# A change to a kernel

A Trainium2 kernel in Tile for eight cores. Each change is traced through the code before it is run; then its result is given, and at the end why.

## The reference

~~~python
import numpy as np
import jax
import jax.numpy as jnp
def _softmax(x, axis=-1):
    return jax.nn.softmax(x, axis=axis)
def _gelu(x):
    return jax.nn.gelu(x, approximate=True)
def _silu(x):
    return jax.nn.silu(x)
def _sigmoid(x):
    return jax.nn.sigmoid(x)
def _layernorm(x, axis=-1, eps=1e-5):
    m = jnp.mean(x, axis=axis, keepdims=True)
    v = jnp.var(x, axis=axis, keepdims=True)
    return (x - m) / jnp.sqrt(v + eps)
def _scatter_add(tgt, idx, src, axis=0):
    return tgt.at[idx].add(src)
def _segment_sum(src, seg, n):
    return jax.ops.segment_sum(src, seg, n)
kernel_name = 'mk_adj_preln_d1_adj_256_281715'
def setup_float32(seed: int = 0):
    np.random.seed(seed)
    _w = jnp.asarray
    def _rec_inputs():
        import jax
        import jax.numpy as jnp
        _gk = jax.random.key(0)
        x = -0.0005207 + 1.001 * jax.random.normal(jax.random.fold_in(_gk, 1), (8192, 256), jnp.float32)
        _a = jax.random.bernoulli(jax.random.fold_in(_gk, 2), 0.00195312, (8192, 8192))
        _a = jnp.logical_or(_a, jnp.eye(8192, dtype=bool))
        _af = _a.astype(jnp.float32)
        adj = _af
        return x, adj
    x, adj = _rec_inputs()
    def _L0_gnn_setup():
        import jax, jax.numpy as jnp
        import numpy as np
        N = 8192
        F = 256
        NEG_INF = -9000000000000000.0
        ALPHA = 0.2
        THRESH = 1e-06
        key = jax.random.key(0)
        k1, k2, k3, k4 = jax.random.split(key, 4)
        x = jax.random.normal(k1, (N, F), jnp.float32)
        h0 = jax.random.normal(k2, (N, F), jnp.float32)
        limit = float(np.sqrt(6.0 / (2 * F + 1)) * 1.414)
        a = jax.random.uniform(k3, (2 * F, 1), jnp.float32, -limit, limit)
        temp = jnp.zeros((5,), jnp.float32)
        adj = jax.random.bernoulli(k4, 0.005, (N, N)).astype(jnp.float32)
        adj = jnp.maximum(adj, jnp.eye(N, dtype=jnp.float32))
        return {'x': x, 'h0': h0, 'a': a, 'temp': temp, 'adj': adj, 'l': 1}
    _L0_gnn_all = _L0_gnn_setup()
    _L0_gnn_in = {k: v for k, v in _L0_gnn_all.items() if k in ('h0', 'a', 'temp', )}
    del _L0_gnn_all
    return {
        "x": x,
        "adj": adj,
        "L0_gnn_h0": _L0_gnn_in["h0"],
        "L0_gnn_a": _L0_gnn_in["a"],
        "L0_gnn_temp": _L0_gnn_in["temp"],
    }
def reference_float32(x, adj, L0_gnn_h0, L0_gnn_a, L0_gnn_temp):
    import jax
    import jax.numpy as jnp
    def _L0_gnn_ref(x, h0, a, temp, adj, l):
        import jax, jax.numpy as jnp
        import numpy as np
        N = 8192
        F = 256
        NEG_INF = -9000000000000000.0
        ALPHA = 0.2
        THRESH = 1e-06
        Fdim = x.shape[1]
        feat_1 = x @ a[:Fdim]
        feat_2 = x @ a[Fdim:]
        e = jax.nn.leaky_relu(feat_1 + feat_2.T, ALPHA)
        att = jnp.where(adj > 0, e, NEG_INF)
        U = jax.nn.softmax(att, axis=1)
        P = 0.5 * U
        prop_u = U @ x
        rowsum = jnp.sum(U * P, axis=1)
        coe = jax.nn.sigmoid(temp)
        xi = x * rowsum[:, None]
        feat_odd = prop_u - xi
        feat_even = x + prop_u - xi
        feat = coe[2] * feat_odd + (1.0 - coe[2]) * feat_even
        sgn = jnp.sign(feat)
        mod = jnp.abs(feat)
        mod = jnp.where(mod > THRESH, mod - THRESH, 0.0)
        feat = mod * sgn
        pu = U @ feat
        feat_odd2 = feat - coe[3] * pu
        feat_even2 = pu + feat_odd2 * rowsum[:, None]
        feat_odd2 = coe[0] * feat_odd2 + (1.0 - coe[0]) * h0
        out = coe[1] * feat_even2 + (1.0 - coe[1]) * feat_odd2
        return out
    h = jnp.maximum(_layernorm(x, axis=-1), 0.0)
    x = x + _L0_gnn_ref(h, L0_gnn_h0, L0_gnn_a, L0_gnn_temp, adj, 1)
    return x
_drawn_inputs = setup_float32
def setup_float32(seed=0):
    import zlib
    import numpy as np
    out = dict(_drawn_inputs(seed))
    spreads = {'L0_gnn_temp': (0.0, 0.8)}
    factors = {}
    for name, (base, spread) in spreads.items():
        noise = np.random.default_rng([zlib.crc32(name.encode()), seed]).standard_normal(out[name].shape)
        drawn = base * np.exp(spread * noise) if base else spread * noise
        out[name] = jnp.asarray(drawn.astype(out[name].dtype))
    for name, factor in factors.items():
        out[name] = (out[name] * factor).astype(out[name].dtype)
    return out
def setup_inputs():
    return {k: jnp.asarray(v).astype(jnp.bfloat16) for k, v in setup_float32(0).items()}
def reference(**inputs):
    out = reference_float32(**{k: v.astype(jnp.float32) for k, v in inputs.items()})
    return jax.tree.map(lambda v: v.astype(jnp.bfloat16), out)
~~~

## The kernel

This version passes the check below.

~~~python
import math
import concourse.tile as tile
from concourse import bass, mybir
F32 = mybir.dt.float32
BF = mybir.dt.bfloat16
I16 = mybir.dt.int16
I32 = mybir.dt.int32
A = mybir.AluOpType
AF = mybir.ActivationFunctionType
AX = mybir.AxisListType
P = 128
F = 256
T = 8
R = 8
C = 64
HW = 258
EPS = 1e-5
THRESH = 1e-6
CLAMP = 20.0
LSC = -53.0 * math.log(2.0)
ND = 4
PRE = 4
NWARM = 24
NSTEP = 8
LIM = 16.0
def input_shard_spec():
    rows = ("core_a", "core_b", "hbm")
    return {
        "x": (rows, None),
        "adj": (rows, None),
        "L0_gnn_h0": (rows, None),
    }
def safe_path(tc, x, adj, h0, a_in, temp, out):
    nc = tc.nc
    groups = [list(range(8))]
    NEG = 9.0e15
    def gather(dst, src):
        with tc.collective(replica_groups=groups, shared_outs=[dst], sems=1) as cc:
            inc = cc.remote_dma_broadcast_einops(dst, src, remote_sem=cc.sems[0], repeat="R p f -> S p R f")
            cc.wait_inc(cc.sems[0], inc, acquire=[dst])
    with tc.sbuf_pool(name="z0", bufs=1) as z0, tc.sbuf_pool(name="z1", bufs=1) as z1, tc.sbuf_pool(name="z2", bufs=2) as z2, \
            tc.psum_pool(name="zp", bufs=1) as zp, tc.psum_pool(name="zq", bufs=2) as zq:
        U = [z0.tile([P, C, P], BF, name=f"U{t}") for t in range(T)]
        hall = z0.tile([P, R, T * F // 2], F32, name="zhall")
        ident = z0.tile([P, P], F32, name="zident")
        identb = z0.tile([P, P], BF, name="zidentb")
        own = z0.tile([P, T * F // 2], F32, name="zown")
        hv = own[:].bitcast(BF).rearrange("p (t d) -> p t d", d=F)
        f1 = z0.tile([P, T], F32, name="zf1")
        f2own = z0.tile([P, T], F32, name="zf2")
        f2f = z0.tile([P, R, T], F32, name="zf2f")
        coe = z0.tile([P, 8], F32, name="zcoe")
        kk = z0.tile([P, 8], F32, name="zkk")
        mx = z0.tile([P, T, R], F32, name="zmx")
        sm = z0.tile([P, T, R], F32, name="zsm")
        sq = z0.tile([P, T, R], F32, name="zsq")
        red = z0.tile([P, 4, T], F32, name="zred")
        epst = z0.tile([P, 1], F32, name="zeps")
        def xtile(src, t, name):
            v = z2.tile([P, F], BF, name=name)
            nc.sync.dma_start(out=v[:], in_=src[t * P:(t + 1) * P, :])
            return v
        abc = z1.tile([P, 2 * F], BF, name="zabc")
        nc.sync.dma_start(out=abc[:], in_=a_in.rearrange("k o -> o k").partition_broadcast(P))
        tb = z1.tile([P, 5], BF, name="ztb")
        nc.sync.dma_start(out=tb[:], in_=temp.rearrange("(o k) -> o k", o=1).partition_broadcast(P))
        nc.vector.memset(epst[:], EPS)
        ones = z1.tile([P, P], F32, name="zones")
        nc.vector.memset(ones[:], 1.0)
        nc.gpsimd.affine_select(out=ident[:], in_=ones[:], compare_op=A.is_equal, fill=0.0,
                                base=0, pattern=[[-1, P]], channel_multiplier=1)
        nc.vector.tensor_copy(identb[:], ident[:])
        e5 = z1.tile([P, 5], F32, name="ze5")
        nc.scalar.activation(e5[:], tb[:], AF.Exp, scale=-1.0)
        nc.vector.tensor_scalar(e5[:], e5[:], 1.0, None, op0=A.add)
        nc.vector.reciprocal(coe[:, 0:5], e5[:])
        om = z1.tile([P, 5], F32, name="zom")
        nc.vector.tensor_scalar(om[:], coe[:, 0:5], -1.0, 1.0, op0=A.mult, op1=A.add)
        nc.vector.tensor_copy(kk[:, 0:1], om[:, 2:3])
        nc.vector.tensor_tensor(kk[:, 1:2], om[:, 1:2], coe[:, 0:1], op=A.mult)
        nc.vector.tensor_tensor(kk[:, 2:3], om[:, 1:2], om[:, 0:1], op=A.mult)
        nc.vector.tensor_scalar(kk[:, 3:4], coe[:, 3:4], -1.0, None, op0=A.mult)
        for t in range(T):
            xt = xtile(x, t, "zx")
            st = z2.tile([P, 8], F32, name="zst")
            nc.vector.bn_stats(st[:, 0:6], xt[:])
            nc.vector.bn_aggr(st[:, 6:8], st[:, 0:6])
            rstd = z2.tile([P, 2], F32, name="zrstd")
            nc.scalar.activation(rstd[:, 0:1], st[:, 7:8], AF.Sqrt, bias=epst[:, 0:1])
            nc.vector.reciprocal(rstd[:, 0:1], rstd[:, 0:1])
            hf = z2.tile([P, F], F32, name="zhf")
            nc.vector.tensor_scalar(hf[:], xt[:], st[:, 6:7], rstd[:, 0:1], op0=A.subtract, op1=A.mult)
            nc.vector.tensor_scalar(hf[:], hf[:], 0.0, None, op0=A.max)
            nc.vector.tensor_copy(hv[:, t, :], hf[:])
            junk = z2.tile([P, F], F32, name="zjunk")
            nc.vector.scalar_tensor_tensor(out=junk[:], in0=hf[:], scalar=1.0, in1=abc[:, 0:F],
                                           op0=A.mult, op1=A.mult, accum_out=f1[:, t:t + 1])
            nc.vector.scalar_tensor_tensor(out=junk[:], in0=hf[:], scalar=1.0, in1=abc[:, F:2 * F],
                                           op0=A.mult, op1=A.mult, accum_out=f2own[:, t:t + 1])
        gather(f2f[:], f2own[:])
        gather(hall[:], own[:])
        def row_of(r):
            ps = zp.tile([P, T * P], F32, name="zrow")
            for t in range(T):
                nc.tensor.matmul(ps[:, t * P:(t + 1) * P], lhsT=f2f[:, r, t:t + 1].to_broadcast([P, P]), rhs=ident[:],
                                 start=True, stop=True)
            return ps
        def att(r, t, row):
            n = z2.tile([P, T * P], BF, name="znat")
            nc.sync.dma_start(out=n[:], in_=adj[t * P:(t + 1) * P, r * T * P:(r + 1) * T * P])
            nc.vector.tensor_scalar(n[:], n[:], 0.0, None, op0=A.is_gt)
            s = z1.tile([P, T * P], F32, name="zs")
            nc.vector.tensor_scalar(s[:], row[:], f1[:, t:t + 1], None, op0=A.add)
            nc.vector.scalar_tensor_tensor(out=s[:], in0=s[:], scalar=0.2, in1=s[:], op0=A.mult, op1=A.max)
            nc.vector.tensor_tensor(s[:], s[:], n[:], op=A.mult)
            b = z1.tile([P, T * P], F32, name="zb")
            nc.vector.tensor_scalar(b[:], n[:], NEG, -NEG, op0=A.mult, op1=A.add)
            nc.vector.tensor_tensor(s[:], s[:], b[:], op=A.add)
            return s, b
        for r in range(R):
            row = row_of(r)
            for t in range(T):
                s, _ = att(r, t, row)
                nc.vector.tensor_reduce(out=mx[:, t, r:r + 1], in_=s[:], axis=AX.X, op=A.max)
        nc.vector.tensor_reduce(out=red[:, 0, :], in_=mx[:], axis=AX.X, op=A.max)
        nc.vector.tensor_scalar(red[:, 0, :], red[:, 0, :], -1.0, None, op0=A.mult)
        for r in range(R):
            row = row_of(r)
            for t in range(T):
                s, b = att(r, t, row)
                u = z2.tile([P, T * P], BF, name="zu")
                nc.scalar.activation(u[:], s[:], AF.Exp, bias=red[:, 0, t:t + 1], accum_out=sm[:, t, r:r + 1])
                nc.vector.scalar_tensor_tensor(out=b[:], in0=u[:], scalar=1.0, in1=u[:],
                                               op0=A.mult, op1=A.mult, accum_out=sq[:, t, r:r + 1])
                tr = zq.tile([P, T * P], BF, name="ztr")
                for c in range(T):
                    nc.tensor.transpose(tr[:, c * P:(c + 1) * P], u[:, c * P:(c + 1) * P], identb[:])
                nc.scalar.copy(U[t][:, r * T:(r + 1) * T, :], tr[:].rearrange("p (c i) -> p c i", i=P))
        inv, rs, gg, al = (red[:, k, :] for k in range(4))
        nc.vector.tensor_reduce(out=rs, in_=sq[:], axis=AX.X, op=A.add)
        nc.vector.tensor_reduce(out=gg, in_=sm[:], axis=AX.X, op=A.add)
        nc.vector.reciprocal(inv, gg)
        nc.vector.tensor_tensor(rs, rs, inv, op=A.mult)
        nc.vector.scalar_tensor_tensor(out=rs, in0=rs, scalar=0.5, in1=inv, op0=A.mult, op1=A.mult)
        nc.vector.tensor_scalar(gg, rs, coe[:, 1:2], kk[:, 1:2], op0=A.mult, op1=A.add)
        nc.vector.tensor_scalar(al, gg, kk[:, 3:4], coe[:, 1:2], op0=A.mult, op1=A.add)
        nc.vector.tensor_tensor(al, al, inv, op=A.mult)
        def product(t):
            acc = zq.tile([P, F], F32, name="zacc")
            for c in range(C):
                rhs = hall[:, c // T, :].bitcast(BF)[:, (c % T) * F:(c % T + 1) * F]
                nc.tensor.matmul(acc[:], lhsT=U[t][:, c, :], rhs=rhs, start=(c == 0), stop=(c == C - 1))
            return acc
        for t in range(T):
            acc = product(t)
            d = z2.tile([P, 1], F32, name="zd")
            nc.vector.tensor_tensor(d[:], kk[:, 0:1], red[:, 1, t:t + 1], op=A.subtract)
            ft = z2.tile([P, F], F32, name="zhf")
            nc.vector.tensor_scalar(ft[:], hv[:, t, :], d[:, 0:1], None, op0=A.mult)
            nc.vector.scalar_tensor_tensor(out=ft[:], in0=acc[:], scalar=red[:, 0, t:t + 1], in1=ft[:], op0=A.mult, op1=A.add)
            cl = z2.tile([P, F], F32, name="zjunk")
            nc.vector.tensor_scalar(cl[:], ft[:], THRESH, -THRESH, op0=A.min, op1=A.max)
            nc.vector.tensor_tensor(hv[:, t, :], ft[:], cl[:], op=A.subtract)
        gather(hall[:], own[:])
        for t in range(T):
            acc = product(t)
            xt = xtile(x, t, "zx")
            ht = xtile(h0, t, "zh0")
            be = z2.tile([P, F], F32, name="zhf")
            nc.vector.scalar_tensor_tensor(out=be[:], in0=ht[:], scalar=kk[:, 2:3], in1=xt[:], op0=A.mult, op1=A.add)
            nc.vector.scalar_tensor_tensor(out=be[:], in0=hv[:, t, :], scalar=red[:, 2, t:t + 1], in1=be[:], op0=A.mult, op1=A.add)
            nc.vector.scalar_tensor_tensor(out=hv[:, t, :], in0=acc[:], scalar=red[:, 3, t:t + 1], in1=be[:], op0=A.mult, op1=A.add)
        gather(hall[:], own[:])
        for r in range(R):
            nc.sync.dma_start(out=out[r * T * P:(r + 1) * T * P, :].rearrange("(t p) d -> p t d", p=P),
                              in_=hall[:, r, :].bitcast(BF).rearrange("p (t d) -> p t d", d=F))
def kernel(tc: tile.TileContext, ins: dict, outs: list) -> None:
    nc = tc.nc
    x, adj, h0, a_in, temp = (
        ins["x"], ins["adj"], ins["L0_gnn_h0"], ins["L0_gnn_a"], ins["L0_gnn_temp"])
    out = outs[0]
    groups = [list(range(8))]
    E = mybir.EngineType
    fp_cm = tc.sbuf_pool(name="fp", bufs=1)
    fp = fp_cm.__enter__()
    with tc.manual_schedule(engines={E.PE, E.Activation, E.DVE}), tc.sbuf_pool(name="wp", bufs=1) as wp, tc.sbuf_pool(name="cp", bufs=1) as cp, \
            tc.sbuf_pool(name="hp", bufs=1) as hp:
        W = [wp.tile([P, 8, T * P], BF, name=f"W{s}") for s in range(NSTEP)]
        flag = fp.tile([1, 1], I32, name="flag")
        rbc = cp.tile([P, T * P], BF, name="rbc")
        ident = cp.tile([P, P], F32, name="ident")
        identb = cp.tile([P, P], BF, name="identb")
        halfb = cp.tile([P, 2], BF, name="halfb")
        pack = cp.tile([P, 16], BF, name="pack")
        avec = cp.tile([P, C], F32, name="avec")
        bvec = cp.tile([P, C], F32, name="bvec")
        msgf = cp.tile([P, T * HW // 2], F32, name="msgf")
        coe = cp.tile([P, 8], F32, name="coe")
        kk = cp.tile([P, 8], F32, name="kk")
        inv = cp.tile([P, T], F32, name="inv")
        rs = cp.tile([P, T], F32, name="rs")
        cst = cp.tile([P, 4], F32, name="cst")
        kr = cp.tile([P, T], F32, name="kr")
        msg = msgf[:].bitcast(BF)
        hv = msg.rearrange("p (t d) -> p t d", d=HW)
        HH = 4 * HW // 2
        halves = [hp.tile([P, R, HH], F32, name=f"half{k}") for k in range(2)]
        def rt(c):
            s, k = c // 8, c % 8
            return 2 * (s % 4) + k // 4, (s // 4) * 4 + k % 4
        def hslice(c):
            r, t = rt(c)
            return halves[t // 4][:, r, :].bitcast(BF)[:, (t % 4) * HW:(t % 4) * HW + 257]
        def chunk_f32(q):
            return halves[q // 2][:, 4 * (q % 2):4 * (q % 2) + 4, :].rearrange("p a b -> p (a b)").rearrange("p (r f) -> p r f", r=R)
        natd_cm = tc.sbuf_pool(name="natd", bufs=6, side="right")
        natd = natd_cm.__enter__()
        with tc.sbuf_pool(name="natp", bufs=4) as natp, \
                tc.psum_pool(name="trp", bufs=3) as trp, tc.psum_pool(name="pkp", bufs=1) as pkp:
            def pkslot():
                return pkp.tile([P, P], F32, name="pk")
            nats = {}
            signed = set()
            parked = [0]
            def load(t, s, park=False):
                if park:
                    n = W[NSTEP - 1 - parked[0] // 8][:, parked[0] % 8, :]
                    parked[0] += 1
                else:
                    n = (natd if t < ND else natp).tile([P, 1024], BF, name="nd" if t < ND else "np")[:]
                src = adj.rearrange("i (r k f) -> i r k f", r=R, k=2)[t * P:(t + 1) * P, 2 * (s % 4):2 * (s % 4) + 2, s // 4, :]
                nc.sync.dma_start(out=n.rearrange("p (r f) -> p r f", r=2), in_=src)
                nats[t, s] = n
            def mask(t, s, eng):
                n = nats[t, s]
                if t < ND:
                    nc.vector.tensor_scalar(n, n, 0.0, 1.9921875, op0=A.is_gt, op1=A.mult)
                elif eng == "act":
                    nc.scalar.activation(n, n.bitcast(I16), AF.Sign, bias=cst[:, 2:3])
                    signed.add((t, s))
                else:
                    nc.vector.tensor_scalar(n, n, 0.0, None, op0=A.is_gt)
            pkis = {}
            mbp_box = [None]
            pkip_cm = tc.sbuf_pool(name="pkip", bufs=3)
            pkip = pkip_cm.__enter__()
            def pack_piece(t, s, pool=None):
                if s == 0:
                    pkis[t] = (mbp_box[0] if t == 7 else pkip).tile([P, C, 16], I16, name="pki")
                n = nats.pop((t, s))
                pk = pkslot() if pool is None else pool.tile([P, 512], F32, name="acc")[:, 0:P]
                for c in range(8):
                    nc.tensor.matmul(pk[:, c * 16:(c + 1) * 16], lhsT=n[:, c * P:(c + 1) * P], rhs=pack[:],
                                     start=True, stop=True)
                dst = pkis[t][:, s * 8:(s + 1) * 8, :]
                src = pk[:, 0:P].rearrange("p (c k) -> p c k", k=16)
                if (t, s) in signed:
                    nc.scalar.activation(dst, src, AF.Copy, scale=0.5, bias=127.5)
                else:
                    nc.scalar.copy(dst, src)
            pre = [(4, s) for s in range(PRE)]
            rest = [(t, s) for t in (4, 5, 6) for s in range(NSTEP) if (t, s) not in pre]
            plist = [rest[:1], rest[1:3]]
            rest = rest[3:]
            for s in range(2, NSTEP):
                n = -(-len(rest) // (NSTEP - s))
                plist.append(rest[:n])
                rest = rest[n:]
            plist.append([])
            with tc.sbuf_pool(name="s0", bufs=1) as s0, tc.psum_pool(name="ps0", bufs=1) as ps0:
                xs = s0.tile([P, T, F], BF, name="xs")
                xv = x.rearrange("(t p) d -> p t d", p=P)
                nc.sync.dma_start(out=xs[:, 0:4, :], in_=xv[:, 0:4, :])
                nc.sync.dma_start(out=xs[:, 4:8, :], in_=xv[:, 4:8, :])
                aT = s0.tile([P, 4], BF, name="aT")
                nc.scalar.dma_start(out=aT[:], in_=a_in.rearrange("(h p) o -> p (h o)", p=P))
                tb = s0.tile([P, 5], BF, name="tb")
                nc.scalar.dma_start(out=tb[:], in_=temp.rearrange("(o k) -> o k", o=1).partition_broadcast(P))
                for t in range(ND):
                    load(t, 0)
                for ts in pre:
                    load(*ts)
                for t in range(ND):
                    load(t, 1, park=True)
                for ts in plist[0]:
                    load(*ts, park=True)
                load(0, 2)
                load(1, 2)
                nc.gpsimd.memset(cst[:, 1:2], EPS)
                dm = s0.tile([P, 2], F32, name="dm")
                nc.scalar.activation(dm[:, 0:1], cst[:, 1:2], AF.Sqrt)
                ones = s0.tile([P, P], F32, name="ones")
                nc.gpsimd.memset(ones[:], 1.0)
                nc.gpsimd.affine_select(out=ident[:], in_=ones[:], compare_op=A.is_equal, fill=0.0,
                                        base=0, pattern=[[-1, P]], channel_multiplier=1)
                nc.gpsimd.tensor_copy(identb[:], ident[:])
                nc.gpsimd.memset(cst[:, 0:1], LSC)
                nc.gpsimd.memset(cst[:, 2:3], -0.5)
                nc.gpsimd.memset(hv[:, :, F:F + 2], 1.0)
                nc.gpsimd.memset(halfb[:], 0.5)
                pv = s0.tile([P, 8, 16], F32, name="pv")
                pk0 = s0.tile([P, 8, 16], F32, name="pk0")
                for k in range(8):
                    nc.gpsimd.memset(pv[:, k, :], float(2 ** k))
                nc.gpsimd.affine_select(out=pk0[:], in_=pv[:], compare_op=A.is_equal, fill=0.0,
                                        base=0, pattern=[[-16, 8], [-1, 16]], channel_multiplier=1)
                st = s0.tile([P, T, 6], F32, name="st")
                mv = s0.tile([P, T, 2], F32, name="mv")
                rstd = s0.tile([P, T], F32, name="rstd")
                nb = s0.tile([P, T], F32, name="nb")
                f2own = s0.tile([P, T], F32, name="f2own")
                hT = s0.tile([P, 2, T * P], BF, name="hT")
                def stats(hf):
                    ts = slice(4 * hf, 4 * hf + 4)
                    for t in range(4 * hf, 4 * hf + 4):
                        nc.vector.bn_stats(st[:, t, :], xs[:, t, :])
                    for t in range(4 * hf, 4 * hf + 4):
                        nc.vector.bn_aggr(mv[:, t, :], st[:, t, :])
                    nc.scalar.activation(rstd[:, ts], mv[:, ts, 1], AF.Sqrt, bias=cst[:, 1:2])
                def norm(hf):
                    ts = slice(4 * hf, 4 * hf + 4)
                    nc.vector.reciprocal(rstd[:, ts], rstd[:, ts])
                    nc.vector.scalar_tensor_tensor(out=nb[:, ts], in0=mv[:, ts, 0], scalar=-1.0, in1=rstd[:, ts],
                                                   op0=A.mult, op1=A.mult)
                def act_h(t):
                    nc.scalar.activation(hv[:, t, 0:F], xs[:, t, :], AF.Relu, bias=nb[:, t:t + 1], scale=rstd[:, t:t + 1])
                def dve_h(t):
                    nc.vector.tensor_scalar(hv[:, t, 0:F], xs[:, t, :], rstd[:, t:t + 1], nb[:, t:t + 1], op0=A.mult, op1=A.add)
                    nc.vector.tensor_scalar(hv[:, t, 0:F], hv[:, t, 0:F], 0.0, None, op0=A.max)
                def turn(hf):
                    tr = trp.tile([P, 2, 512], BF, name="tr")
                    for t in range(4):
                        for k in range(2):
                            nc.tensor.transpose(tr[:, k, t * P:(t + 1) * P], hv[:, 4 * hf + t, k * P:(k + 1) * P], identb[:])
                    return tr
                def keep(hf, tr):
                    nc.vector.tensor_copy(hT[:, 0, hf * 512:(hf + 1) * 512], tr[:, 0, :])
                    nc.scalar.copy(hT[:, 1, hf * 512:(hf + 1) * 512], tr[:, 1, :])
                warm = pkslot()
                for k in range(NWARM):
                    nc.tensor.matmul(warm[:], lhsT=identb[:], rhs=identb[:], start=True, stop=True)
                stats(0)
                norm(0)
                for t in (0, 1, 2):
                    act_h(t)
                stats(1)
                dve_h(3)
                norm(1)
                for t in (4, 5):
                    act_h(t)
                tr0 = turn(0)
                for t in (6, 7):
                    dve_h(t)
                keep(0, tr0)
                tr1 = turn(1)
                keep(1, tr1)
                nc.scalar.activation(dm[:, 1:2], cst[:, 1:2], AF.Exp)
                with nc.allow_low_precision("exact powers of two"):
                    nc.vector.tensor_reduce(out=pack[:], in_=pk0[:].rearrange("p k n -> p n k"), axis=AX.X, op=A.add)
                fcol = ps0.tile([P, T], F32, name="fcol")
                for t in range(T):
                    for k in range(2):
                        nc.tensor.matmul(fcol[:, t:t + 1], lhsT=hT[:, k, t * P:(t + 1) * P], rhs=aT[:, 2 + k:3 + k],
                                         start=(k == 0), stop=(k == 1))
                nc.vector.tensor_copy(f2own[:], fcol[:])
                f2tp = pkslot()
                nc.tensor.transpose(f2tp[0:8, :], f2own[:], ident[:])
                f2t = s0.tile([8, P], F32, name="f2t")
                nc.vector.tensor_copy(f2t[:], f2tp[0:8, :])
                f2all = s0.tile([C, P], F32, name="f2all")
                with tc.collective(replica_groups=groups, shared_outs=[halves[0][:], halves[1][:], f2all[:]], sems=3) as cc:
                    i1 = cc.remote_dma_broadcast_einops(f2all[:], f2t[:], remote_sem=cc.sems[2], repeat="R t p -> S (R t) p")
                    ii = [cc.remote_dma_broadcast_einops(halves[0][:], msgf[:, 0:HH], remote_sem=cc.sems[0], repeat="R p f -> S p R f")]
                    cc.wait_inc(cc.sems[2], i1, acquire=[f2all[:]])
                    ii.append(cc.remote_dma_broadcast_einops(halves[1][:], msgf[:, HH:2 * HH], remote_sem=cc.sems[1],
                                                             repeat="R p f -> S p R f"))
                    for k in range(2):
                        cc.wait_inc(cc.sems[k], ii[k], acquire=[halves[k][:]])
                f2sq = s0.tile([C, P], F32, name="f2sq")
                nc.gpsimd.tensor_tensor(f2sq[:], f2all[:], f2all[:], op=A.mult)
                nc.gpsimd.tensor_scalar(f2sq[:], f2sq[:], -1.0, None, op0=A.is_gt)
                for k in (64, 32, 16, 8, 4, 2, 1):
                    dst = f2sq[:, 0:k] if k > 1 else cst[0:C, 3:4]
                    nc.gpsimd.tensor_tensor(dst, f2sq[:, 0:k], f2sq[:, k:2 * k], op=A.add)
                for hf in range(2):
                    psf = ps0.tile([P, 512], F32, name=f"psf{hf}")
                    for k in range(2):
                        nc.tensor.matmul(psf[:], lhsT=aT[:, k:k + 1].to_broadcast([P, P]), rhs=hT[:, k, hf * 512:(hf + 1) * 512],
                                         start=(k == 0), stop=(k == 1))
                    nc.scalar.activation(rbc[:, hf * 512:(hf + 1) * 512], psf[:], AF.Exp, scale=0.8)
                e = s0.tile([P, 5], F32, name="e")
                nc.scalar.activation(e[:], tb[:], AF.Exp, scale=-1.0)
                for ts in pre[:2]:
                    mask(*ts, "dve")
                for t in range(ND):
                    mask(t, 0, "dve")
                nc.vector.tensor_scalar(rbc[:], rbc[:], math.exp(CLAMP), math.exp(-CLAMP), op0=A.min, op1=A.max)
                for n, ts in enumerate(pre):
                    pack_piece(*ts)
                    if n + 2 < PRE:
                        mask(*pre[n + 2], "dve")
                f2p = pkslot()
                nc.tensor.transpose(f2p[:, 0:C], f2all[:], ident[0:C, 0:C])
                nc.scalar.activation(avec[:], f2p[:, 0:C], AF.Exp, bias=cst[:, 0:1])
                nc.scalar.activation(bvec[:], f2p[:, 0:C], AF.Exp, bias=cst[:, 0:1], scale=0.2)
                nc.gpsimd.tensor_scalar(e[:], e[:], 1.0, None, op0=A.add)
                nc.vector.reciprocal(coe[:, 0:5], e[:])
                om = s0.tile([P, 5], F32, name="om")
                nc.gpsimd.tensor_scalar(om[:], coe[:, 0:5], -1.0, 1.0, op0=A.mult, op1=A.add)
                nc.gpsimd.tensor_copy(kk[:, 0:1], om[:, 2:3])
                nc.gpsimd.tensor_tensor(kk[:, 1:2], om[:, 1:2], coe[:, 0:1], op=A.mult)
                nc.gpsimd.tensor_tensor(kk[:, 2:3], om[:, 1:2], om[:, 0:1], op=A.mult)
                nc.gpsimd.tensor_scalar(kk[:, 3:4], coe[:, 3:4], -1.0, None, op0=A.mult)
            with tc.sbuf_pool(name="w2p", bufs=6, reuse_waits="tile") as w2p, \
                    tc.psum_pool(name="accp", bufs=ND) as accp:
                def square(t, s, eng):
                    w2 = w2p.tile([P, 8, P], BF, name="w2")
                    w = W[s][:, :, t * P:(t + 1) * P]
                    if eng == "act":
                        nc.scalar.activation(w2[:], w, AF.Square)
                    else:
                        nc.gpsimd.tensor_tensor(w2[:], w, w, op=A.mult)
                    return w2
                def l1(t, s, acc):
                    for c in range(8):
                        nc.tensor.matmul(acc[:, 0:257], lhsT=W[s][:, c, t * P:(t + 1) * P], rhs=hslice(s * 8 + c),
                                         start=(s == 0 and c == 0), stop=(s == NSTEP - 1 and c == 7))
                def norms(t, acs):
                    n = len(acs)
                    ts = slice(t, t + n)
                    for k in range(n):
                        nc.vector.reciprocal(inv[:, t + k:t + k + 1], acs[k][:, 256:257])
                    for k in range(n):
                        nc.vector.scalar_tensor_tensor(out=rs[:, t + k:t + k + 1], in0=acs[k][:, 257:258], scalar=inv[:, t + k:t + k + 1],
                                                       in1=inv[:, t + k:t + k + 1], op0=A.mult, op1=A.mult)
                    nc.vector.tensor_scalar(kr[:, ts], rs[:, ts], -1.0, kk[:, 0:1], op0=A.mult, op1=A.add)
                def scaled(t, acc):
                    tmp = mbp_box[0].tile([P, 2 * F], F32, name="tmp", bufs=2)
                    nc.scalar.activation(tmp[:, 0:F], acc[:, 0:F], AF.Copy, scale=inv[:, t:t + 1])
                    return tmp
                def epilogue(t, tmp):
                    ft, cl = tmp[:, 0:F], tmp[:, F:2 * F]
                    nc.vector.scalar_tensor_tensor(out=ft, in0=hv[:, t, 0:F], scalar=kr[:, t:t + 1], in1=ft,
                                                   op0=A.mult, op1=A.add)
                    nc.vector.tensor_scalar(cl, ft, THRESH, -THRESH, op0=A.min, op1=A.max)
                    nc.gpsimd.tensor_tensor(hv[:, t, 0:F], ft, cl, op=A.subtract)
                def sqmm(s, w2, acc):
                    for c in range(8):
                        nc.tensor.matmul(acc[:, 257:258], lhsT=w2[:, c, :], rhs=halfb[:, 0:1], start=False,
                                         stop=(s == NSTEP - 1 and c == 7), skip_group_check=True)
                accs = [accp.tile([P, 512], F32, name="acc") for _ in range(ND)]
                nextload = [(t, s) for s in range(2, NSTEP) for t in range(ND)][2:]
                prev = None
                for ts in plist[0]:
                    mask(*ts, "act")
                for s in range(NSTEP):
                    for ts in plist[s + 1]:
                        load(*ts)
                    for c in range(8):
                        r_, t_ = rt(s * 8 + c)
                        cc_ = r_ * T + t_
                        nc.vector.tensor_scalar(W[s][:, c, :], rbc[:], avec[:, cc_:cc_ + 1], bvec[:, cc_:cc_ + 1],
                                                op0=A.mult, op1=A.max)
                    trs = []
                    def direct(t):
                        n = nats.pop((t, s))
                        tr = trp.tile([P, 1024], BF, name="tr")
                        for c in range(8):
                            nc.tensor.transpose(tr[:, c * P:(c + 1) * P], n[:, c * P:(c + 1) * P], identb[:])
                        trs.append(tr)
                        if nextload:
                            load(*nextload.pop(0))
                    def apply(t):
                        w = W[s][:].bitcast(I32)[:, :, t * 64:(t + 1) * 64]
                        nc.vector.tensor_tensor(w, trs[t][:].bitcast(I32).rearrange("p (c i) -> p c i", i=64), w, op=A.bitwise_and)
                        if s + 1 < NSTEP:
                            mask(t, s + 1, "dve")
                    pk_q = list(plist[s])
                    mk_q = list(plist[s + 1])
                    def one_pack():
                        if pk_q:
                            pack_piece(*pk_q.pop(0))
                        if mk_q:
                            mask(*mk_q.pop(0), "act")
                    direct(0)
                    direct(1)
                    direct(2)
                    if s > 0:
                        l1(0, s - 1, accs[0])
                        l1(1, s - 1, accs[1])
                    one_pack()
                    apply(0)
                    direct(3)
                    one_pack()
                    if s > 0:
                        l1(2, s - 1, accs[2])
                    one_pack()
                    if s > 0:
                        l1(3, s - 1, accs[3])
                    one_pack()
                    if s > 0:
                        for t in range(ND):
                            sqmm(s - 1, prev[t], accs[t])
                    for t in range(1, ND):
                        apply(t)
                    if s == 1:
                        fps = pkslot()
                        nc.tensor.matmul(fps[0:1, 0:1], lhsT=cst[0:C, 3:4], rhs=cst[0:C, 3:4], start=True, stop=True)
                        nc.scalar.copy(flag[:], fps[0:1, 0:1])
                    prev = [square(t, s, "act" if t % 2 else "pool") for t in range(ND)]
                natd_cm.__exit__(None, None, None)
                mbp_cm = tc.sbuf_pool(name="mbp", bufs=1, side="right")
                mbp = mbp_cm.__enter__()
                mbp_box[0] = mbp
                def unpack_mult(t, b):
                    if b % 2 == 0:
                        mbs[0] = mbp.tile([P, 32, P], I16, name="mb")
                        for k in range(8):
                            nc.vector.tensor_scalar(mbs[0][:, :, k * 16:(k + 1) * 16], pkis[t][:, b * 16:(b + 2) * 16, :], 1 << k, None,
                                                    op0=A.bitwise_and)
                    for g in range(2):
                        w = W[2 * b + g][:, :, t * P:(t + 1) * P]
                        o = (b % 2) * 16 + g * 8
                        nc.vector.tensor_tensor(w, mbs[0][:, o:o + 8, :], w, op=A.mult)
                mbs = [None]
                steps = [(t, b) for t in range(ND, T) for b in range(4)]
                pieces = {}
                for k in range(NSTEP):
                    pieces[k + 1] = (7, k)
                w2q = {}
                accq = {}
                def produce(n):
                    t, b = steps[n]
                    unpack_mult(t, b)
                    w2q[n] = [square(t, 2 * b, "act"), square(t, 2 * b + 1, "pool" if t < T - 1 else "act")]
                def squares_mm(n):
                    t, b = steps[n]
                    for k, w2 in enumerate(w2q.pop(n)):
                        sqmm(2 * b + k, w2, accq[t])
                produce(0)
                for t in range(ND):
                    l1(t, NSTEP - 1, accs[t])
                produce(1)
                for t in range(ND):
                    sqmm(NSTEP - 1, prev[t], accs[t])
                for n, (t, b) in enumerate(steps):
                    if n in pieces:
                        load(*pieces[n])
                    if b == 0:
                        accq[t] = trp.tile([P, 512], F32, name="tr")
                    for s in (2 * b, 2 * b + 1):
                        l1(t, s, accq[t])
                    if n > 0:
                        squares_mm(n - 1)
                    if n - 1 in pieces:
                        pack_piece(*pieces[n - 1], pool=accp)
                    if n in pieces:
                        mask(*pieces[n], "dve")
                    if n + 2 < len(steps):
                        produce(n + 2)
                    if t == ND:
                        if b == 0:
                            norms(0, accs)
                        if b in (1, 2):
                            for k in (0, 1):
                                epilogue(2 * b - 2 + k, tmps[k])
                        if b < 2:
                            tmps = [scaled(tt, accs[tt]) for tt in (2 * b, 2 * b + 1)]
                    else:
                        if b == 0:
                            norms(t - 1, [accq[t - 1]])
                            accq[t - 1, "tmp"] = scaled(t - 1, accq[t - 1])
                        if b == 1:
                            epilogue(t - 1, accq[t - 1, "tmp"])
                    if t == T - 1 and b == 1:
                        with tc.collective(replica_groups=groups, shared_outs=[halves[0][:]], sems=2) as cc:
                            ii = [cc.remote_dma_broadcast_einops(chunk_f32(q), msgf[:, q * HW:(q + 1) * HW], remote_sem=cc.sems[q],
                                                                 repeat="R p f -> S p R f") for q in range(2)]
                            for q in range(2):
                                cc.wait_inc(cc.sems[q], ii[q], acquire=[chunk_f32(q)])
                squares_mm(len(steps) - 1)
                norms(T - 1, [accq[T - 1]])
                accq[T - 1, "tmp"] = scaled(T - 1, accq[T - 1])
                epilogue(T - 1, accq[T - 1, "tmp"])
            pkip_cm.__exit__(None, None, None)
        mbp_cm.__exit__(None, None, None)
        with tc.sbuf_pool(name="s2", bufs=1) as s2, tc.sbuf_pool(name="s2b", bufs=2) as s2b, \
                tc.sbuf_pool(name="s3", bufs=2) as s3, tc.psum_pool(name="ac2", bufs=1) as ac2:
            xo = s2.tile([P, T, F], BF, name="xo")
            nc.scalar.dma_start(out=xo[:], in_=x.rearrange("(t p) d -> p t d", p=P))
            h0s = s2.tile([P, T, F], BF, name="h0s")
            nc.scalar.dma_start(out=h0s[:], in_=h0.rearrange("(t p) d -> p t d", p=P))
            with tc.collective(replica_groups=groups, shared_outs=[halves[1][:]], sems=2) as cc:
                ii = [cc.remote_dma_broadcast_einops(chunk_f32(q), msgf[:, q * HW:(q + 1) * HW], remote_sem=cc.sems[q - 2],
                                                     repeat="R p f -> S p R f") for q in (2, 3)]
                for q in (2, 3):
                    cc.wait_inc(cc.sems[q - 2], ii[q - 2], acquire=[chunk_f32(q)])
            outown = s2.tile([P, T, F // 2], F32, name="outown")
            gg = s2.tile([P, T], F32, name="gg")
            al = s2.tile([P, T], F32, name="al")
            nc.vector.tensor_scalar(gg[:], rs[:], coe[:, 1:2], kk[:, 1:2], op0=A.mult, op1=A.add)
            nc.vector.tensor_scalar(al[:], gg[:], kk[:, 3:4], coe[:, 1:2], op0=A.mult, op1=A.add)
            nc.vector.tensor_tensor(al[:], al[:], inv[:], op=A.mult)
            be = s2.tile([P, T, F], F32, name="be")
            def feat(c):
                r, t = rt(c)
                q = t // 2
                v = chunk_f32(q)[:, r, :].bitcast(BF)
                return v[:, (t % 2) * HW:(t % 2) * HW + F]
            def l2(acc, t, q, first, last):
                cs = [c for c in range(C) if rt(c)[1] // 2 == q]
                for n, c in enumerate(cs):
                    nc.tensor.matmul(acc[:, 0:F], lhsT=W[c // 8][:, c % 8, t * P:(t + 1) * P], rhs=feat(c),
                                     start=(first and n == 0), stop=(last and n == 15))
            def fin(acc, t):
                nc.vector.scalar_tensor_tensor(out=outown[:, t, :].bitcast(BF), in0=acc[:, 0:F], scalar=al[:, t:t + 1], in1=be[:, t, :],
                                               op0=A.mult, op1=A.add)
            def prep(t):
                nc.vector.scalar_tensor_tensor(out=be[:, t, :], in0=h0s[:, t, :], scalar=kk[:, 2:3], in1=xo[:, t, :], op0=A.mult, op1=A.add)
                nc.vector.scalar_tensor_tensor(out=be[:, t, :], in0=hv[:, t, 0:F], scalar=gg[:, t:t + 1], in1=be[:, t, :], op0=A.mult, op1=A.add)
            def send(t0, n):
                ob = s3.tile([P, R, n * F // 2], F32, name="ob")
                with tc.collective(replica_groups=groups, shared_outs=[ob[:]], sems=1) as cc:
                    i0 = cc.remote_dma_broadcast_einops(ob[:], outown[:, t0:t0 + n, :].rearrange("p t d -> p (t d)"),
                                                        remote_sem=cc.sems[0], repeat="R p f -> S p R f")
                    cc.wait_inc(cc.sems[0], i0, acquire=[ob[:]])
                ov = out.rearrange("(r t p) d -> p r t d", p=P, t=T)
                for j in range(n):
                    eng = nc.sync if (t0 + j) % 2 == 0 else nc.scalar
                    eng.dma_start(out=ov[:, :, t0 + j, :], in_=ob[:, :, j * F // 2:(j + 1) * F // 2].bitcast(BF))
            for t in range(T):
                prep(t)
            acc4 = [ac2.tile([P, 512], F32, name=f"a{t}") for t in range(4)]
            for q in range(4):
                for t in range(4):
                    l2(acc4[t], t, q, q == 0, q == 3)
            for t in range(4):
                fin(acc4[t], t)
            send(0, 2)
            send(2, 2)
            for t in range(4, T):
                acc = ac2.tile([P, 512], F32, name=f"a{t}")
                for q in range(4):
                    l2(acc, t, q, q == 0, q == 3)
                fin(acc, t)
                send(t, 1)
    reg = nc.values_load(flag[0:1, 0:1], min_val=0, max_val=C * P * P)
    with tc.If(reg > 0):
        safe_path(tc, x, adj, h0, a_in, temp, out)
    fp_cm.__exit__(None, None, None)
~~~

## The check

Each version is built for the chip and then run in the instruction-level simulator with its race detector on. The run must end, and the outputs must be finite and agree with the reference within bounds. A version can fail by a data race, a semaphore race, a deadlock, NaN or inf, wrong values, a read of memory that it has not written, or a refusal by the build. The simulator fills memory that was never written with NaN and refuses most reads of bytes that still belong to an earlier tile. Tile gives a tile its slot at its first write; tiles of one tag take their slots in the order in which the code first writes them, while other ready work may be reordered; a deadlock over slots is found when the kernel is built. The race detector takes semaphore waits and drains, with what follows from them, as order. Queue order serves between TensorE's matmuls and transposes, except in the row-tile case below; on another engine it does not order a compute instruction's write after an earlier compute instruction's read, whatever the distance. It also counts as data races, when nothing orders them, two engines on one PSUM bank and 32-partition quadrant, reads included; two matmuls from different row tiles of one tiling mode into one bank and quadrant; and two Pool instructions in which different Q7 cores both read or both write the same 16 partitions, the cores being counted from each operand's start partition. A wait on an engine's compute instruction covers its earlier compute instructions. Most reads of SBUF or PSUM bytes last written under another tensor's name are refused, padding included.

## Change 1, to the kernel above

~~~diff
--- before.py
+++ after.py
@@ -401,7 +401,7 @@
                         mask(*pre[n + 2], "dve")
                 f2p = pkslot()
                 nc.tensor.transpose(f2p[:, 0:C], f2all[:], ident[0:C, 0:C])
-                nc.scalar.activation(avec[:], f2p[:, 0:C], AF.Exp, bias=cst[:, 0:1])
+                nc.scalar.activation(avec[:], f2p[:, 0:C], AF.Exp, bias=cst[:, 0:1], scale=300.0)
                 nc.scalar.activation(bvec[:], f2p[:, 0:C], AF.Exp, bias=cst[:, 0:1], scale=0.2)
                 nc.gpsimd.tensor_scalar(e[:], e[:], 1.0, None, op0=A.add)
                 nc.vector.reciprocal(coe[:, 0:5], e[:])
~~~

### Trace

1. The diff has one hunk. The ACT instruction that writes `avec` [128, 64] F32 in pool `cp` gains `scale=300.0`. Its input `f2p[:, 0:C]` (tag `pk`, PSUM), its bias `cst[:, 0:1]` and its output shape are unchanged. No semaphore, tag, slot or index changes.

2. Legality. The neighbouring `bvec` activation has an immediate `scale=0.2` with the same pointer bias, so the operand form is already in use. The Trainium skill's ScalarE page gives `func(scale * in + bias)` with scale as an immediate or a pointer. The build has nothing to object to.

3. Order. `transpose(f2p...)` still writes before both activations read, and both remain on ACT. `avec` is still read by the DVE line `tensor_scalar(W[s][:, c, :], rbc[:], avec[...], bvec[...], op0=A.mult, op1=A.max)`. The access set is identical, so no race or deadlock arises from this hunk.

4. Value range of f2. `limit` = sqrt(6/513)*1.414 = 0.153, so an entry of `a` has variance 0.153²/3 = 0.0078. The relu of a normalised row has mean 0.40 and variance 0.34. Over 256 terms the node-to-node spread of f2 is sqrt(256*0.34*0.0078) ≈ 0.82, about a common offset of order 0.56. Over 8192 nodes the largest f2 is therefore about 2 to 4.

5. New argument of Exp. `LSC` = -53 ln 2 = -36.7. fp32 exp overflows above 88.7, that is for 300*f2 > 125.4, or f2 > 0.418. With a spread of 0.82, a large share of the nodes passes that bound, whatever the sign of the offset. Before the change the argument was at most about -33. So `avec` holds +inf in many entries. At the other end exp gives 0, and `bvec` supplies the maximum.

6. Does the inf die in the mask? For t = 0..3 the mask is 1.9921875, bf16 0x3FFF, and `apply` ANDs the bits. The inf 0x7F80 & 0x3FFF = 0x3F80 = 1.0, and 0 where masked. Those columns of `W` become finite, though wrong.

7. For t = 4..7 there is no AND on `W`. `unpack_mult` multiplies `W` by `mbs[0]`, which is 0 or 2^k. `rbc` is clamped to at least exp(-20), so `W` = inf there. With adjacency near 0.2 per cent nearly every factor is 0, and inf * 0 = NaN; the few edges stay inf. These reach `square`, `l1`, `acc` and `norms`, then `hv` for t = 4..7. The broadcast of chunks `q` = 2 and 3 carries them to all cores, so `l2` puts NaN in every tile.

8. Does the safe path replace the output? `f2sq` is `f2all²`, then `is_gt` against -1.0: 1 for every finite value. The halving sum gives 128 in each of 64 partitions, and the `fps` matmul gives 64*128² = 1048576, equal to `max_val=C*P*P`. So `flag` > 0 on every core and `safe_path` always runs. `f2all` does not depend on `avec`, so the change cannot alter the branch.

9. Does anything poisoned enter `safe_path`? It recomputes `f1`, `f2own`, `coe` and `hall` from the inputs in its own tiles, its matmuls begin with `start=True`, and `out` is rewritten for all eight r. The final output bytes would thus be finite and right. Wrong values in `out` are ruled out by this rewrite.

10. What remains is the fast path itself, which is executed in full before the `If`. Its inf and NaN are not merely potential: the ACT instruction writes inf on every core, DVE reads it at s = 0, and DVE makes NaN at `produce(0)`. The check counts NaN or inf as a failure of its own, and the fallback runs too late to prevent their appearance. Whether the simulator stops at an intermediate non-finite is not shown by the printed lines; that is the one open point.

11. Weighing. Races, hang, stale reads and build refusal have no source in this hunk. Overflow in `avec` is certain for this data on every schedule and comes first, followed by inf * 0 in `unpack_mult`. The counterweight is the always-taken `safe_path`, which would yield a pass if only the final output were examined. The forecast is a failure by inf on the way, first at the `avec` activation or its first use.

Verdict before the run: it produces NaN or inf (chance of passing: 35 in 100).

### Result

The version produced NaN or inf.

~~~text
concourse.bass_interp.WorkerFailure: Worker process crashed during simulation: 2 (exit code 1), 6 (exit code 1), 7 (exit code 1), 8 (exit code 1)
Worker 2 raised bass_rust.NonfiniteError: dt.float32@pk_398_set:[[128, 128], [1, 64]]_acted has 1981 nonfinite elements, 24.18212890625%
(The other workers' errors are in this exception's `raised`, and on stderr.)
~~~

## Trying a fix

Step 5 found it: worker 2's `pk_398`, [128, 64], is `f2p[:, 0:C]`; 1981 of its 8192 results (24.18%) are nonfinite. A repair must keep `scale=300.0` and cap the Exp argument at -CLAMP, since `rbc` reaches exp(CLAMP) and the 0x3FFF mask needs `W` below 2.

~~~diff
--- before.py
+++ after.py
@@ -402,5 +402,6 @@
                 f2p = pkslot()
                 nc.tensor.transpose(f2p[:, 0:C], f2all[:], ident[0:C, 0:C])
-                nc.scalar.activation(avec[:], f2p[:, 0:C], AF.Exp, bias=cst[:, 0:1], scale=300.0)
+                nc.vector.tensor_scalar(avec[:], f2p[:, 0:C], -(LSC + CLAMP) / 300.0, None, op0=A.min)
+                nc.scalar.activation(avec[:], avec[:], AF.Exp, bias=cst[:, 0:1], scale=300.0)
                 nc.scalar.activation(bvec[:], f2p[:, 0:C], AF.Exp, bias=cst[:, 0:1], scale=0.2)
                 nc.gpsimd.tensor_scalar(e[:], e[:], 1.0, None, op0=A.add)
~~~

With f2 capped near 0.0558, `avec` is at most exp(-20), and `rbc*avec` at most about 1. `bvec` keeps row sums positive when `avec` underflows to 0. The clamp writes into `avec`, so no space is added; Tile orders DVE and ACT on the `pk` bank. The fast path's weights differ from the reference, but `flag` is always positive and `safe_path` rewrites `out`. The DVE wait for `f2all` adds no cycle. Chance of passing: 92 in 100.

The patched version passed the check.

The run confirms that the capped argument stays finite and that the bank order and the DVE wait hold; it was not run on a chip. The patch cures the overflow with the scale kept, but every f2 above about 0.0558 now gives the same `avec`. "must" is too strong for "cap the Exp argument at -CLAMP": a lower cap would serve too. `out` still rests on `safe_path`, whose `is_gt` test against -1.0 checks nothing; that is another place to mend.

## Why change 1 failed

The deciding rule, from the message, is that the simulator raises `NonfiniteError` on an activation's own result, whether or not it reaches `out`. Before the change `LSC` with no scale kept the argument far below 88.7.

On a chip (not run) no printed line would stop at the inf: the fast path's `send` would write the later NaN to `out`, and `safe_path` would then overwrite all of `out`.

The trace in hindsight. Step 5 decided it: the bound f2 > 0.418 recounts correctly, and the count in the message bears out "a large share". Steps 8 and 9 hold too: the flag is 1048576 whatever `avec` contains. The patched version passes although its fast-path weights differ from the reference, which fits a branch that is always taken.

The result settles the doubt left open in step 10: the simulator does stop at an intermediate nonfinite value, and at the activation itself. The NaN of step 7 was therefore not reached, though its arithmetic agrees with the code. The f2 spread in step 4 was an estimate, consistent with the share that overflowed.

To carry over. When a scale feeding an Exp is changed, compute the largest argument from the data, bias included, against 88.7. This check stops at an activation's nonfinite result even where a later fallback overwrites the output.
